# A change to a kernel

A Trainium2 kernel in raw Bass for eight cores. Each change is traced through the code before it is run; then its result is given, and at the end why.

## The inputs

The reference program's inputs, by name, type and shape, before any split over the cores:

~~~text
L0_attn_x: float32 [16, 2048, 1024]
L0_attn_ln1_w: float32 [1024]
L0_attn_ln1_b: float32 [1024]
L0_attn_in_proj_w: float32 [4256, 1024]
L0_attn_conv_w: float32 [2176, 4]
L0_attn_conv_b: float32 [2176]
L0_attn_dt_bias: float32 [32]
L0_attn_A_log: float32 [32]
L0_attn_D: float32 [32]
L0_attn_norm_w: float32 [2048]
L0_attn_out_proj_w: float32 [1024, 2048]
L0_attn_ln2_w: float32 [1024]
L0_attn_ln2_b: float32 [1024]
L0_attn_mlp_w1: float32 [4096, 1024]
L0_attn_mlp_b1: float32 [4096]
L0_attn_mlp_w2: float32 [1024, 4096]
L0_attn_mlp_b2: float32 [1024]
L0_ffn_W1: float32 [1024, 4096]
L0_ffn_b1: float32 [4096]
L0_ffn_quantum_phases: float32 [4096]
L0_ffn_quantum_weights_real: float32 [4096]
L0_ffn_quantum_weights_imag: float32 [4096]
L0_ffn_W2: float32 [4096, 1024]
L0_ffn_b2: float32 [1024]
~~~

## The kernel

This version passes the check below. Parts that the changes do not touch are left out, as marked.

~~~python
import math
import numpy as np
import concourse.bass as bass
import concourse.mybir as mybir
from concourse.bass_utils import run_bass_kernel_spmd
F32 = mybir.dt.float32
F16 = mybir.dt.float16
AF = mybir.ActivationFunctionType
ALU = mybir.AluOpType
D = 1024
DI = 2048
NPAIR = 16
DFF = 4096
LSEQ = 2048
T = 4096
TT = 512
NT = T // TT
EPS = 1e-5
NCORE = 8
NCH = 35
XW = 516
NSLOT = 5
KC = 32
KD = 40
MASKED = -30000.0
PI_HI = 3.140625
PI_LO = math.pi - 3.140625
RND = 12582912.0
PCOL = {}
# ... lines 30 to 35 left out
NPRM = _c
class Sem:
    def __init__(self, handle, name):
        self.h = handle
        self.name = name
        self.n = 0
class Prog:
    def __init__(self, nc):
        self.nc = nc
        self.q = {e: [] for e in ("pe", "act", "dve", "pool", "sp")}
        self.own = {e: self.sem("s_" + e) for e in ("pe", "act", "dve", "pool")}
        self.met = {}
    def sem(self, name):
        return Sem(self.nc.alloc_semaphore(name), name)
    def emit(self, e, fn, after=(), sem=None, amt=1, mark=True):
        need = {}
        for tok in after:
            if tok is None:
                continue
            s, v = tok
            if v > self.met.get((e, s.name), 0):
                need[s.name] = (s, v) if s.name not in need or need[s.name][1] < v else need[s.name]
        for s, v in need.values():
            self.met[(e, s.name)] = v
        tok = None
        if sem is None and mark:
            sem = self.own[e]
        if sem is not None:
            sem.n += amt
            tok = (sem, sem.n)
        self.q[e].append((tuple(need.values()), fn, sem, amt))
        return tok
    def dma(self, e, out, in_, after, sem):
        return self.emit(e, lambda g: g.dma_start(out=out, in_=in_), after, sem, 16)
    def finalize(self, blk):
        def runner(name):
            def body(eng):
                for waits, fn, sem, amt in self.q[name]:
                    for s, v in waits:
                        eng.wait_ge(s.h, v)
                    if fn is not None:
                        ins = fn(eng)
                        if sem is not None:
                            ins.then_inc(sem.h, amt)
            return body
        blk.tensor(runner("pe"))
# ... lines 82 to 86 left out
    def __init__(self, items):
        self.items = items
        self.i = 0
        self.hold = [() for _ in items]
    def take(self):
        for _ in self.items:
            k = self.i
            self.i = (self.i + 1) % len(self.items)
            if self.hold[k] is not None:
                after = self.hold[k]
                self.hold[k] = None
                return k, self.items[k], after
        raise AssertionError("ring empty")
    def put(self, k, *toks):
        assert self.hold[k] is None
        self.hold[k] = toks
def build_program():
    nc = bass.Bass("TRN2", target_bir_lowering=False)
    dram = lambda n, sh, dt, k="Internal": nc.dram_tensor(n, sh, dt, kind=k).ap()
    xin = dram("xin", [128, 8 * T], F32, "ExternalInput")
# ... lines 107 to 122 left out
    B = Prog(nc)
    sb = lambda n, sh, dt: nc.alloc_sbuf_tensor(n, sh, dt)
    actb = sb("actb", [128, 32 * TT], F16)
    zx = sb("zx", [128, 16 * TT + 18 * XW], F16)
    X = [sb(f"X{i}", [128, 8 * TT], F16) for i in range(4)]
    H = [sb(f"H{i}", [128, 8 * TT], F16) for i in range(2)]
    wslot = [sb(f"w{i}", [128, 2048], F16) for i in range(NSLOT)]
    L = sb("L", [128, 4096], F16)
    R = [sb(f"R{i}", [128, 512], F16) for i in range(2)]
    RE = [sb(f"RE{i}", [128, 512], F16) for i in range(2)]
# ... lines 133 to 143 left out
    mean = sb("mean", [128, 512], F32)
    rs = sb("rs", [128, 512], F32)
    r12 = sb("r12", [128, 512], F32)
# ... lines 147 to 158 left out
    sbar = sb("sbar", [128, 18 * 4], F16)
    dAb = sb("dA", [128, 64], F32)
    pbank = [nc.alloc_psum_tensor(f"pb{i}", [128, 512], F32) for i in range(8)]
    pf = [p[:, :] for p in pbank]
    ph = [p[:, :].bitcast(F16) for p in pbank]
    dense = Ring([0, 1, 2, 3])
    dering = Ring([4, 5])
    tuy = Ring([6, 7])
    P = lambda n, c=0: prm[:, PCOL[n][0] + c:PCOL[n][0] + c + 1]
    PW = lambda n: prm[:, PCOL[n][0]:PCOL[n][0] + PCOL[n][1]]
    px = lambda i, w=32: prx[:, 32 * i:32 * i + w]
    sbias, Kc = px(0), px(1)
    pxa, pxb, pxc, pxd = (rms[:, 32 * i:32 * i + 32] for i in range(4))
    hb2 = prx[:, 64:72]
    epsc = prx[:, 72:73]
    eps2c = prx[:, 73:74]
    onec = prx[:, 74:75]
    Aneg = prx[:, 75:76]
    zeroc = prx[:, 76:77]
    zc = lambda i: zx[:, i * TT:(i + 1) * TT]
    XS0 = 16 * TT
    xrow = lambda c, a, b: zx[:, XS0 + c * XW + a:XS0 + c * XW + b]
    xdat = lambda c: xrow(c, 4, XW)
    xs_all = zx[:, XS0:XS0 + 18 * XW].rearrange("p (c t) -> p c t", c=18)
    ch = lambda t, c: t[:, c * TT:(c + 1) * TT]
    def mm(out, lhsT, rhs, start, stop, after=(), mark=False, tp=None):
        return B.emit("pe", lambda e: e.matmul(out, lhsT, rhs, start=start, stop=stop, tile_position=tp),
                      after, mark=mark)
    def tr(out, in_, iden, after=(), mark=False):
        return B.emit("pe", lambda e: e.transpose(out, in_, iden), after, mark=mark)
    def act(out, in_, func, after=(), bias=0.0, scale=1.0):
        if func == AF.Copy or (func in (AF.Square, AF.Exp, AF.Silu) and isinstance(bias, float)):
            return B.emit("act", lambda e: e.activation(out, in_, func, scale=scale), after)
        return B.emit("act", lambda e: e.activation(out, in_, func, bias=bias, scale=scale), after)
    def ts(out, in_, s1, s2, o0, o1=None, after=()):
        if o1 is None:
            return B.emit("dve", lambda e: e.tensor_scalar(out, in_, s1, None, o0), after)
        return B.emit("dve", lambda e: e.tensor_scalar(out, in_, s1, s2, o0, o1), after)
    def tt(out, a, b, op, after=()):
        return B.emit("dve", lambda e: e.tensor_tensor(out, a, b, op), after)
    def stt(out, a, s, b, o0, o1, after=()):
        return B.emit("dve", lambda e: e.scalar_tensor_tensor(out, a, s, b, o0, o1), after)
    def cp(out, in_, after=(), eng="dve"):
        return B.emit(eng, lambda e: e.tensor_copy(out, in_), after)
    def fill(out, v, after=(), eng="dve"):
        return B.emit(eng, lambda e: e.memset(out, v), after)
    agenda = {}
    state = {"pos": 0}
    def at(pos, fn, *args):
        assert pos > state["pos"], (pos, state["pos"])
        agenda.setdefault(pos, []).append((fn, args))
    def tick():
        state["pos"] += 1
        for fn, args in agenda.pop(state["pos"], ()):
            fn(*args)
    g_c = B.sem("g_c")
    y_c = B.sem("y_c")
    y_c2 = B.sem("y_c2")
    t_prm = B.dma("sp", prm[:, :], c_prm, (), y_c)
    t_cst = B.dma("sp", iden32[:, :], c_iden[0:64, 0:64], (), y_c2)
    B.dma("pool", iden16[:, :], c_iden, (), g_c)
    t_id16 = B.dma("pool", neg[:, :], c_low, (), g_c)
    xsem = [B.sem(f"x_ld{i}") for i in range(4)]
    xfree = [()] * 4
    tok = {}
    def load_x(key, t, src, slot):
        assert xfree[slot] is not None
        tok[key] = B.dma("pool", X[slot][:, :], src, xfree[slot], xsem[slot])
        xfree[slot] = None
    ttile = lambda d, t: d[:, t * 8 * TT:(t + 1) * 8 * TT]
    load_x(("x", 1, 0), 0, ttile(xin, 0), 0)
    v_ones = fill(ones16[:, :], 1.0)
    fill(epsc, EPS)
    fill(eps2c, EPS * EPS)
    fill(onec, 1.0)
    fill(zeroc, 0.0)
    t_zero = fill(carry[:, :], 0.0)
    fill(sbar[:, :], 0.0)
    for buf in [BT2] + dxb:
        fill(buf[:, :], 0.0)
    t = ts(pxa, PW("th"), 1.0 / math.pi, RND, ALU.mult, ALU.add, (t_prm,))
    t = ts(pxa, pxa, -RND, None, ALU.add, after=(t,))
    t = stt(pxb, pxa, -PI_HI, PW("th"), ALU.mult, ALU.add, (t,))
    t = stt(pxb, pxa, -PI_LO, pxb, ALU.mult, ALU.add, (t,))
    t_r = t
    a1 = act(pxc, pxb, AF.Sin, (t_r,), scale=0.5)
# ... lines 245 to 254 left out
    t_prep = ts(hb2, PW("b2"), 0.5, None, ALU.mult)
    NUNIT = {"f1": 16, "f2": 16, "ip": 18, "op": 8, "m1": 16, "m2": 16}
# ... lines 257 to 288 left out
    def load_unit(after):
        i = wstate["next"]
        if i >= len(units):
            return
        wstate["next"] += 1
        k, u = units[i]
        s = i % NSLOT
        cols = min(2048, wsrc[k].shape[1] - u * 2048)
        sl = wslot[s][:, 0:cols]
        part = slice(u * 2048, u * 2048 + cols)
        if (k, u) in incache:
            loaded[i] = B.dma("sp", sl, cache[k][:, part], tuple(after) + tuple(incache[(k, u)]), wsem[s])
        else:
            loaded[i] = B.dma("pool", sl, wsrc[k][:, part], after, wcsem[s])
            incache[(k, u)] = (B.dma("sp", cache[k][:, part], sl, (loaded[i],), wbsem[s]),)
    def unit(k, u):
        i = wstate["use"]
        assert units[i] == (k, u), (units[i], k, u)
        wstate["use"] += 1
        return wslot[i % NSLOT], loaded[i], i
    def unit_done(i, t_pe):
        k, u = units[i]
        after = [t_pe]
        if i < 32:
            after += list(incache[(k, u)])
        load_unit(after)
    for _ in range(NSLOT):
        load_unit(())
    load_x(("x", 1, 1), 1, ttile(xin, 1), 1)
    for k in range(2):
        fill(RE[k][:, :], 0.0, eng="pool")
        t = fill(R[k][:, :], 0.0, eng="pool")
        B.dma("pool", R[k][KC:KD, :], c_neg, (t,), g_c)
    t = fill(L[:, :], 0.0, eng="pool")
    t_ind = B.dma("pool", L[0:KD, :], c_ind, (t,), g_c)
    csem = [B.sem(f"cast{i}") for i in range(2)]
    cast_i = [0]
    def cast_job(k, a, b):
        s = csem[cast_i[0] % 2]
        cast_i[0] += 1
        t_c = B.dma("pool", cache[k][:, a:b], wsrc[k][:, a:b], ((s, s.n),) if s.n else (), s)
        for u in range(a // 2048, (b + 2047) // 2048):
            incache[(k, u)] = incache.get((k, u), ()) + (t_c,)
    jobs = []
    for k in ("ip", "m1", "m2"):
        tot = wsrc[k].shape[1]
        jobs += [(k, a, min(a + 4096, tot)) for a in range(0, tot, 4096)]
    for j, job in enumerate(jobs):
        at(700 + 65 * j, cast_job, *job)
    opst = Ring([0, 1])
    opsem = [B.sem(f"op_ld{i}") for i in range(2)]
    opwb = [B.sem(f"op_wb{i}") for i in range(2)]
    opo = {}
    def op_load(j):
        a = j * 512
        k, _, after = opst.take()
        t_l = B.dma("pool", exd[k][:, :], wsrc["op"][:, a:a + 512], after, opsem[k])
        opo[j] = (k, t_l)
    def op_scale(j):
        a = j * 512
        k, t_l = opo[j]
        kc0 = (a // 128) % 16
        nwb = prm[:, PCOL["nw"][0] + kc0:PCOL["nw"][0] + kc0 + 4].unsqueeze(2).to_broadcast([128, 4, 128])
        t_v = tt(Gb[k][:, 0:512].rearrange("p (k m) -> p k m", k=4),
                 exd[k][:, :].rearrange("p (k m) -> p k m", k=4), nwb, ALU.mult,
                 (t_l, (opwb[k], opwb[k].n) if opwb[k].n else None))
        opst.put(k, t_v)
        t_w = B.dma("pool", cache["op"][:, a:a + 512], Gb[k][:, 0:512], (t_v,), opwb[k])
        u = a // 2048
        incache[("op", u)] = incache.get(("op", u), ()) + (t_w,)
    for j in range(32):
        at(1100 + 40 * j, op_load, j)
        at(1120 + 40 * j, op_scale, j)
    sqr = Ring(sqb)
    lntr = Ring(lnt)
    cvr = Ring(cvb)
    tmpr = Ring(tmpb)
    xrr = Ring(xrb)
    hfree = [(), ()]
    def ln_stats(key, src, ready, pos, d, ring, lag):
        st = {}
        def sums(c):
            if c == 0:
                st["s"] = ring.take()
                st["q"] = ring.take()
            ks, bs, af = st["s"]
            st["ts"] = mm(pf[bs], ones16[:, :], ch(src, c), c == 0, c == 7,
                          (af if c == 0 else ()) + (tok[ready(c)], v_ones), mark=(c == 7))
            k, buf, af = sqr.take()
            st[c] = (k, buf, act(buf[:, :], ch(src, c), AF.Square, af + (tok[ready(c)],)))
        def squares(c):
            kq, bq, af = st["q"]
            k, buf, t_a = st[c]
            t_p = mm(pf[bq], ones16[:, :], buf[:, :], c == 0, c == 7,
                     (af if c == 0 else ()) + (t_a,), mark=True)
            sqr.put(k, t_p)
            st["tq"] = t_p
        for c in range(8):
            at(pos + c * d, sums, c)
            at(pos + c * d + lag, squares, c)
        def moments():
            ks, bs, _ = st["s"]
            kq, bq, _ = st["q"]
            af = lnfree["m"]
            t_m = ts(mean[:, :], pf[bs], 1.0 / D, None, ALU.mult, after=(st["ts"],) + af)
            ring.put(ks, t_m)
            k, buf, af = lntr.take()
            t_2 = tt(buf[:, :], mean[:, :], mean[:, :], ALU.mult, (t_m,) + af)
            t_v = stt(buf[:, :], pf[bq], 1.0 / D, buf[:, :], ALU.mult, ALU.subtract, (st["tq"], t_2))
            ring.put(kq, t_v)
            st["var"] = (k, buf, t_v)
        at(pos + 7 * d + lag + 1, moments)
        def roots(both):
            k, buf, t_v = st["var"]
            t_a = act(rs[:, :], buf[:, :], AF.Ln, (t_v, t_prep), bias=epsc)
            if both:
                t_b = act(r12[:, :], buf[:, :], AF.Ln, bias=eps2c, scale=1.0 + EPS)
            t_a2 = act(rs[:, :], rs[:, :], AF.Exp, (t_a,), scale=-0.5)
            lntr.put(k, t_a2)
            tok[key] = (t_a2,)
            if both:
                t_b2 = act(r12[:, :], r12[:, :], AF.Exp, (t_b,), scale=-0.5)
                tok[key] = (t_a2, t_b2)
        return roots
    lnfree = {"m": ()}
    def ln_apply(key, src, kind, hi, pos, d, aff=None):
        st = {}
        out = H[hi]
        def part(c):
            if c == 0:
                assert hfree[hi] is not None
                st["hf"] = hfree[hi]
                hfree[hi] = None
            if c < 8:
                k, buf, af = lntr.take()
                st[c] = (k, buf, tt(buf[:, :], ch(src, c), mean[:, :], ALU.subtract, af + tok[key]))
            if c > 0:
                k, buf, t_1 = st[c - 1]
                if kind == 0:
                    t_h = tt(ch(out, c - 1), buf[:, :], rs[:, :], ALU.mult, (t_1,) + st["hf"])
                    lntr.put(k, t_h)
                else:
                    if kind == 1:
                        t_u = tt(ch(src, c - 1), buf[:, :], rs[:, :], ALU.mult, (t_1,))
                        tok[(key, "u", c - 1)] = t_u
                    t_2 = tt(buf[:, :], buf[:, :], (r12 if kind == 1 else rs)[:, :], ALU.mult, (t_1,))
                    t_h = act(ch(out, c - 1), buf[:, :], AF.Identity, (t_2,) + st["hf"],
                              bias=P(aff + "b", c - 1), scale=P(aff + "w", c - 1))
                    lntr.put(k, t_h)
                tok[(key, "h", c - 1)] = t_h
            if c == 8:
                lnfree["m"] = (t_h, t_1) if kind == 0 else (t_2,)
        for c in range(9):
            at(pos + c * d, part, c)
    strm = vtrm = cvr
    stsem = [B.sem(f"st{i}") for i in range(4)]
    osem = [B.sem(f"xo{i}") for i in range(2)]
    x2sem = [B.sem(f"x2_{i}") for i in range(2)]
    def f_phase(stage, tiles):
        pend = []
        def relu(item):
            ti, fc, k, buf, t_v = item
            dst = (actb[:, :], zx[:, 0:32 * TT])[ti][:, fc * TT:(fc + 1) * TT]
            t_r = ts(dst, buf[:, :], P("b1", fc), 0.0, ALU.add, ALU.max, (t_v,))
            vtrm.put(k, t_r)
            tok[("act", ti, fc)] = t_r
        for fc in range(32):
            if fc % 2 == 0:
                wb, t_w, ui = unit("f1", fc // 2)
            for ti, tl in enumerate(tiles):
                hi = f_h[(stage, tl)]
                kb, bk, af = dense.take()
                for kc in range(8):
                    o = (fc % 2) * 1024 + kc * 128
                    t_pe = mm(pf[bk], wb[:, o:o + 128], ch(H[hi], kc), kc == 0, kc == 7,
                              (af + (t_w,) if kc == 0 else ()) + (tok[(("lnf", stage, tl), "h", kc)],),
                              mark=(kc == 7))
                    tick()
                if fc == 31:
                    hfree[hi] = (t_pe,)
                ks, sbuf, af = strm.take()
                t_s = act(sbuf[:, :], pf[bk], AF.Sin, af + (t_pe, t_prep), bias=sbias[:, fc:fc + 1], scale=0.1)
                kv, vbuf, af = vtrm.take()
                t_v = stt(vbuf[:, :], sbuf[:, :], Kc[:, fc:fc + 1], pf[bk], ALU.mult, ALU.add, af + (t_s,))
                strm.put(ks, t_v)
                dense.put(kb, t_v)
                if pend:
                    relu(pend.pop())
                pend.append((ti, fc, kv, vbuf, t_v))
            if fc % 2 == 1:
                unit_done(ui, t_pe)
        relu(pend.pop())
        for dc in range(8):
            ua = unit("f2", 2 * dc)
            ub = unit("f2", 2 * dc + 1)
            for ti, tl in enumerate(tiles):
                src = (actb[:, :], zx[:, 0:32 * TT])[ti]
                kb, bk, af = dense.take()
                for kc in range(32):
                    wb, t_w, ui = (ua, ub)[kc // 16]
                    o = (kc % 16) * 128
                    t_pe = mm(pf[bk], wb[:, o:o + 128], src[:, kc * TT:(kc + 1) * TT], kc == 0, kc == 31,
                              (af if kc == 0 else ()) + (t_w, tok[("act", ti, kc)]),
                              mark=(kc in (15, 31)))
                    tick()
# ... lines 494 to 501 left out
                if stage == 1:
                    t_v = tt(ch(X[slot], dc), tb[:, :], ch(X[slot], dc), ALU.add, (t_a,))
                    tmpr.put(kt, t_v)
                    if dc == 7:
                        tok[("xd1", tl)] = B.dma("pool", ttile(xd1, tl), X[slot][:, :], (t_v,), stsem[slot])
                        xfree[slot] = (tok[("xd1", tl)],)
                else:
                    t_v = tt(tb[:, :], tb[:, :], ch(X[slot], dc), ALU.add, (t_a,))
                    o = tl * 8 * TT + dc * TT
                    t_o = B.dma("pool", xout[:, o:o + TT], tb[:, :], (t_v,), osem[kt])
                    tmpr.put(kt, t_o)
                    if dc == 7:
                        xfree[slot] = (t_v,)
        ipt["opdone"] = sdone["pe"] = (t_pe,)
    f_h = {}
    f_x = lambda stage, tl: (0, 1, 2, 3, 0, 1, 2, 1)[tl] if stage == 1 else (tl + 3) % 4
    m_x = lambda p: (p + 3) % 4
    def ln_f(stage, tl, hi, pos, apos, d=6, da=6, ring=tuy):
        f_h[(stage, tl)] = hi
        slot = f_x(stage, tl)
        key = ("lnf", stage, tl)
        roots = ln_stats(key, X[slot], lambda c: ("x", stage, tl), pos, d, ring, 9)
        at(pos + 7 * d + 22, roots, False)
        ln_apply(key, X[slot], 0, hi, apos, da)
    sdone = {"pe": (), "dve": (), "act": ()}
    scsem = B.sem("scr_st")
    llsem = B.sem("scr_ld")
    ipt = {}
    def ip_phase(p):
        for g in range(NCH):
# ... lines 532 to 534 left out
            for kc in range(8):
                o = (g % 2) * 1024 + kc * 128
                t_pe = mm(pf[bk], wb[:, o:o + 128], ch(H[1], kc), kc == 0, kc == 7,
                          (af + (t_w,) if kc == 0 else ()) + (tok[(("lnm", p), "h", kc)],),
                          mark=(kc == 7))
                tick()
            if g % 2 == 1 or g == NCH - 1:
                unit_done(ui, t_pe)
            if g == 0:
                t_e = ts(exd[0][0:64, :], pf[bk][0:64, :], P("dtb")[0:64, :], 80.0, ALU.add, ALU.min,
                         (t_pe,) + sdone["act"])
                ipt["dtr"] = t_e
            elif g == 1 or g == 2 or g % 2 == 1:
                c = 15 + g if g in (1, 2) else (g - 3) // 2
                t_e = act(xdat(c), pf[bk], AF.Copy, (t_pe,) + sdone["dve"])
                ipt[("raw", c)] = t_e
            else:
                t_e = act(zc((g - 4) // 2), pf[bk], AF.Silu, (t_pe,) + ipt["opdone"])
                ipt[("z", (g - 4) // 2)] = t_e
            dense.put(kb, t_e)
        hfree[1] = (t_pe,)
    def conv_pair(ca, cb, pos):
        st = {}
        def taps0():
            for c in (ca, cb):
                k, buf, af = cvr.take()
                t_a = act(buf[:, :], xrow(c, 1, 513), AF.Copy, af + (ipt["tail"], ipt[("raw", c)]), scale=P("cw", c * 4))
                st[c] = (k, buf, t_a)
                ipt[("tailout", c)] = cp(sbar[:, c * 4:c * 4 + 3], xrow(c, 513, 516), (ipt[("raw", c)], ipt["tail"]), "pool")
        def taps():
            for j in range(1, 4):
                for c in (ca, cb):
                    k, buf, t_1 = st[c]
                    st[c] = (k, buf, stt(buf[:, :], xrow(c, 1 + j, 513 + j), P("cw", c * 4 + j), buf[:, :],
                                         ALU.mult, ALU.add, (t_1,)))
        def out():
            for c in (ca, cb):
                k, buf, t_1 = st[c]
                t_a = act(xdat(c), buf[:, :], AF.Silu, (t_1, ipt[("tailout", c)]), bias=P("cb", c))
                cvr.put(k, t_a)
                ipt[("xs", c)] = t_a
        at(pos, taps0)
        at(pos + 5, taps)
        at(pos + 26, out)
    def ip_side(p):
        i0 = start[("IP", p)]
        def begin():
            if p % 4 == 0:
                ipt["tail"] = fill(xs_all[:, :, 1:4], 0.0, sdone["pe"] + sdone["dve"])
                if p > 0:
                    t_c = fill(carry[:, :], 0.0, sdone["pe"] + tuple(tok[("carry", i)] for i in range(NPAIR)))
                    for i in range(NPAIR):
                        tok[("carry", i)] = t_c
            else:
                ipt["tail"] = cp(xs_all[:, :, 1:4], sbar[:, :].rearrange("p (c t) -> p c t", c=18)[:, :, 0:3],
                                 sdone["pe"] + sdone["dve"] + (ipt[("tailout", 15)],))
        at(i0 + 1, begin)
        conv_pair(16, 17, i0 + 27)
        for j in range(8):
            conv_pair(2 * j, 2 * j + 1, i0 + 53 + 32 * j)
        dtv, wv, cum = exd[0], exd[1], exd[2]
        hi16 = Gb[0][0:64, 0:512]
        def softplus():
            t_a = act(dtv[0:64, :], dtv[0:64, :], AF.Exp, (ipt["dtr"],))
            ipt["dt"] = act(dtv[0:64, :], dtv[0:64, :], AF.Ln, (t_a,), bias=onec[0:64, :])
        def scans():
            t_a = ts(wv[0:64, :], dtv[0:64, :], Aneg[0:64, :], None, ALU.mult, after=(ipt["dt"],))
            for c in range(4):
                s = slice(c * 128, (c + 1) * 128)
                t_s = B.emit("dve", lambda e, s=s: e.tensor_tensor_scan(
                    cum[0:64, s], wv[0:64, s], zeroc[0:64, :].to_broadcast([64, 128]), 0.0, ALU.add, ALU.add), (t_a,))
            t_h = cp(hi16, cum[0:64, :], (t_s, incache[("op", 7)][-1], incache[("op", 7)][-2]) + sdone["pe"])
            c3 = cum[0:64, :].rearrange("p (c t) -> p c t", c=4)
            ipt["cq"] = tt(wv[0:64, :].rearrange("p (c t) -> p c t", c=4),
# ... lines 609 to 616 left out
            for m in range(2):
                dst = L[KC + 4 * m:KC + 4 * m + 4, :].rearrange("c (k h s) -> c k h s", k=2, h=16)
                for k in range(2):
                    ipt["L"] = B.dma("pool", dst[:, k], src[m, :, k], (t_st, t_ind) + sdone["pe"], llsem)
        def decay():
            ipt["cqe"] = act(wv[0:64, :], wv[0:64, :], AF.Exp, (ipt["cq"],), scale=P("lo")[0:64, :])
        def weights():
            ipt["w"] = tt(wv[0:64, :], wv[0:64, :], dtv[0:64, :], ALU.mult, (ipt["cqe"], ipt["dt"]))
        def turn():
            k, bk, af = tuy.take()
            for c in range(4):
                t_p = tr(pf[bk][:, c * 64:(c + 1) * 64], wv[0:64, c * 128:(c + 1) * 128], iden32[0:64, 0:64],
                         af + (ipt["w"], t_cst), mark=(c == 3))
            ipt["tok"] = cp(tok_dt[:, :], pf[bk][:, 0:256], (t_p,) + sdone["dve"])
            tuy.put(k, ipt["tok"])
        def scores():
# ... lines 633 to 637 left out
            t_v = ts(Sm[:, :], pf[bk], 0.5, None, ALU.mult, after=(t_p,))
            tuy.put(k, t_v)
            ipt["Sm"] = t_v
            k, bk, af = tuy.take()
            for c in range(4):
                o = c * 128
                t_p = tr(ph[bk][:, o:o + 128], xrow(16, 4 + o, 132 + o), iden16[:, :], af + (t_id16,), mark=(c == 3))
            t_v = cp(BT2[:, :].rearrange("p (c x) -> p c x", c=4)[:, :, 0:64],
                     ph[bk][:, 0:512].rearrange("p (c x) -> p c x", c=4)[:, :, 0:64], (t_p,) + sdone["pe"])
            t_v = cp(BT2[:, :].rearrange("p (c x) -> p c x", c=4)[:, :, 128:192],
                     ph[bk][:, 0:512].rearrange("p (c x) -> p c x", c=4)[:, :, 64:128], (t_p,) + sdone["pe"])
            tuy.put(k, t_v)
            ipt["BT2"] = t_v
        at(i0 + 11, softplus)
        at(i0 + 24, scans)
        at(i0 + 44, decay)
        at(i0 + 54, weights)
        at(i0 + 92, turn)
        at(i0 + 108, scores)
    exr = Ring(exd)
    Gr = Ring(Gb)
    Er = Ring(Eb)
    dxr = Ring(dxb)
    dxwr = Ring(dxwb)
    hcr = Ring(hcb)
    ytr = Ring(ytb)
    def padded(buf):
        v = buf[:, :].rearrange("p (c x) -> p c x", c=4)
        return v.rearrange("p c (h f) -> p c h f", f=64)[:, :, 0:3:2, :]
    def ssd_side(p, base, S):
# ... lines 668 to 686 left out
        def decays(i):
            s = ps[i]
            s["ex"] = []
            for j in range(2):
# ... lines 691 to 699 left out
                s["ex"].append((ke, ex, t_a))
        def decay_in(i):
            s = ps[i]
            k, bk, af = dering.take()
            t_p = mm(pf[bk], L[:, i * 256 + 64:i * 256 + 192], RE[i // 8][:, :], True, True, af, mark=True)
            ke, eb, afe = Er.take()
            t_a = act(eb[:, :], pf[bk], AF.Exp, (t_p,) + afe)
            s["dA"] = act(dAb[:, 4 * i:4 * i + 4], pf[bk].rearrange("p (c t) -> p c t", c=4)[:, :, 127], AF.Exp)
            dering.put(k, s["dA"])
            s["E"] = (ke, eb, t_a)
        def gates(i):
            s = ps[i]
            kg, gb, afg = Gr.take()
            for j in range(2):
                ke, ex, t_a = s["ex"][j]
                s["G"] = stt(gb[:, j * 512:(j + 1) * 512], ex[:, :], 1.0, Sm[:, :], ALU.min, ALU.mult,
                             (t_a, ipt["Sm"]) + afg)
                exr.put(ke, s["G"])
            s["Gb"] = (kg, gb)
            ke, eb, t_a = s["E"]
            s["C"] = tt(eb[:, :], eb[:, :], xdat(17), ALU.mult, (t_a, ipt[("xs", 17)]))
        def update(i):
            s = ps[i]
            k, bk, af = tuy.take()
# ... lines 724 to 740 left out
            s["hc"] = kh
        def outputs(i):
            s = ps[i]
            k, bk, af = tuy.take()
# ... lines 745 to 762 left out
            s["y"] = (ky, yb, t_y)
        def gate(i):
            s = ps[i]
            ky, yb, t_y = s["y"]
            t_g = tt(zc(i), yb[:, :], zc(i), ALU.mult, (t_y, ipt[("z", i)]))
            ytr.put(ky)
            tok[("g", i)] = t_g
            if i == NPAIR - 1:
                sdone["dve"] = (t_g,)
                sdone["pe"] = ((B.own["pe"], B.own["pe"].n),)
                sdone["act"] = ((B.own["act"], B.own["act"].n), t_g)
        for i in range(NPAIR + 1):
            b = base + i * S
            if i < NPAIR:
                at(b, turn_x, i)
                at(b + 1, decays, i)
                at(b + 14, decay_in, i)
            if i > 0:
                at(b + 9, outputs, i - 1)
            if i < NPAIR:
                at(b + 15, gates, i)
            if i > 0:
                at(b + 13, gate, i - 1)
            if i < NPAIR:
                at(b + 16, update, i)
        return base + NPAIR * S + 13
    def rms_side(base, S, pos):
        st = {}
        def square(i):
            if i == 0:
                st["b"] = dense.take()
            k, buf, af = sqr.take()
            st[i] = (k, buf, act(buf[:, :], zc(i), AF.Square, af + (tok[("g", i)],)))
        def total(i):
            k, buf, t_a = st[i]
            kb, bk, af = st["b"]
            t_p = mm(pf[bk], ones16[:, :], buf[:, :], i == 0, i == NPAIR - 1, (af if i == 0 else ()) + (t_a,), mark=True)
            sqr.put(k, t_p)
            st["t"] = t_p
        q = pos
        for i in range(NPAIR):
            q = max(q + 8, base + (i + 1) * S + 17)
            at(q, square, i)
            at(q + 11, total, i)
        def root():
            kb, bk, _ = st["b"]
            t_a = act(rms[:, :], pf[bk], AF.Ln, (st["t"], t_prep), bias=epsc, scale=1.0 / DI)
            dense.put(kb, t_a)
            tok["rms"] = act(rms[:, :], rms[:, :], AF.Exp, (t_a,), scale=-0.5)
        at(q + 14, root)
        return q + 15
# ... lines 814 to 831 left out
    def m_phase(p):
        slot = m_x(p)
        for fc in range(32):
# ... lines 835 to 849 left out
        def fetch(dc):
            k, buf, af = xrr.take()
            o = p * 8 * TT + dc * TT
            xq[dc] = (k, buf, B.dma("pool", buf[:, :], xd1[:, o:o + TT], af + (tok[("xd1", p)],), xrsem[k]))
        fetch(0)
        for dc in range(8):
# ... lines 856 to 877 left out
            tok[("xd2", p)] = tok.get(("xd2", p), ()) + (t_s,)
        xfree[slot] = (t_1,)
    def x1_again(p):
        xfree_s = m_x(p)
        assert xfree[xfree_s] is not None
        tok[("x1", p)] = B.dma("pool", X[xfree_s][:, :], ttile(xd1, p), xfree[xfree_s] + (tok[("xd1", p)],), xsem[xfree_s])
        xfree[xfree_s] = None
    def x2_load(tl):
        s = f_x(2, tl)
        assert xfree[s] is not None
        tok[("x", 2, tl)] = B.dma("pool", X[s][:, :], ttile(xd2, tl), xfree[s] + tok[("xd2", tl)], xsem[s])
        xfree[s] = None
    def ln_m(p, pos, rpos, apos, d=5, da=9):
        key = ("lnm", p)
        roots = ln_stats(key, X[m_x(p)], lambda c: ("x1", p), pos, d, tuy, 5)
        at(rpos, roots, True)
        ln_apply(key, X[m_x(p)], 1, 1, apos, da, "ln1")
    lp = start[("F", 1, (0, 1))]
    f_h[(1, 0)], f_h[(1, 1)] = 0, 1
    for tl in (0, 1):
        key = ("lnf", 1, tl)
        roots = ln_stats(key, X[tl], lambda c, tl=tl: ("x", 1, tl), 1, 2, tuy, 3)
        at(30, roots, False)
        ln_apply(key, X[tl], 0, tl, 31, 1)
        for q in range(60):
            for fn, args in agenda.pop(q, ()):
                fn(*args)
    for nxt, prev, hs in (((2, 3), (0, 1), (0, 1)), ((4, 5), (2, 3), (0, 1))):
        b = start[("F", 1, prev)]
        for j, tl in enumerate(nxt):
            at(b + 200 + 100 * j, load_x, ("x", 1, tl), tl, ttile(xin, tl), tl % 4)
            ln_f(1, tl, hs[j], b + 530 + 150 * j, b + 620 + 150 * j)
    b = start[("F", 1, (4, 5))]
    at(b + 150, x1_again, 0)
    at(b + 250, load_x, ("x", 1, 6), 6, ttile(xin, 6), 2)
    ln_m(0, b + 525, b + 590, b + 600, da=8)
    ln_f(1, 6, 0, b + 700, b + 790)
    b = start[("IP", 0)]
    at(b + 10, load_x, ("x", 1, 7), 7, ttile(xin, 7), 1)
    b = start[("F", 1, (6,))]
    ln_f(1, 7, 0, b + 300, b + 390, da=9, ring=dense)
    b = start[("F", 1, (7,))]
    at(b + 10, x1_again, 1)
    for p in range(NT):
        ip_side(p)
        mlike = ("F", 1, (7,)) if p == 0 else ("M", p - 1)
        b = start[mlike]
        if p == 0:
            base, S = start[("F", 1, (6,))] + 6, 56
        else:
            base, S = b + 6, 27
        ssd_side(p, base, S)
        q = rms_side(base, S, b + 262)
        o = start[("OP", p)]
        if p + 1 < NT:
            if p > 0:
                at(b + 20, x1_again, p + 1)
            ln_m(p + 1, b + 452, max(q + 1, b + 509), o + 3, d=6)
        else:
            f_h[(2, 0)] = 1
            at(b + 20, x2_load, 0)
            roots = ln_stats(("lnf", 2, 0), X[f_x(2, 0)], lambda c: ("x", 2, 0), b + 452, 6, tuy, 5)
            at(max(q + 1, b + 509), roots, False)
            ln_apply(("lnf", 2, 0), X[f_x(2, 0)], 0, 1, o + 3, 9)
        nx = o + 128
        key = ("ln2", p)
        st8 = ln_stats(key, X[m_x(p)], lambda c, p=p: ("v", p, c), o + 31, 16, dering, 9)
        at(nx + 34, st8, False)
        ln_apply(key, X[m_x(p)], 2, 0, nx + 40, 8, "ln2")
    b = start[("M", 7)]
    at(b + 5, x2_load, 1)
    at(b + 10, x2_load, 2)
    ln_f(2, 1, 1, b + 60, b + 130, da=9)
    ln_f(2, 2, 0, b + 300, b + 380, da=9)
    for nxt, prev in (((3, 4), (1, 2)), ((5, 6), (3, 4))):
        b = start[("F", 2, prev)]
        for j, tl in enumerate(nxt):
            at(b + 100 + 20 * j, x2_load, tl)
            ln_f(2, tl, 1 - j, b + 530 + 150 * j, b + 620 + 150 * j)
    b = start[("F", 2, (5, 6))]
    at(b + 100, x2_load, 7)
    ln_f(2, 7, 1, b + 530, b + 620)
    for phs in phases:
        assert state["pos"] == start[phs], (phs, state["pos"], start[phs])
# ... lines 962 to 974 left out
def pack_w(wm):
    nk = wm.shape[0] // 128
    nm = wm.shape[1] // 128
    return np.ascontiguousarray(wm.reshape(nk, 128, nm, 128).transpose(1, 2, 0, 3).reshape(128, -1), dtype=np.float32)
def fm_vec(v, nch):
    return np.asarray(v, np.float32).reshape(nch, 128).T
def make_inputs(I):
    f = lambda n: np.asarray(I[n], np.float32)
    wt = f("L0_attn_in_proj_w").T
    bcol, ccol, dcol = wt[:, 4096:4160], wt[:, 4160:4224], wt[:, 4224:4256]
    cols = [dcol[:, 0:16], dcol[:, 0:16], dcol[:, 16:32], dcol[:, 16:32]] * 2 + [bcol, bcol, ccol, ccol]
    for i in range(16):
        cols += [wt[:, 2048 + i * 128:2048 + (i + 1) * 128], wt[:, i * 128:(i + 1) * 128]]
    wip = np.concatenate(cols, 1)
    dup = lambda a: np.concatenate([a[0:2048], a[2048:2112], a[2048:2112], a[2112:2176], a[2112:2176]], 0)
    cw = dup(f("L0_attn_conv_w"))
    cb = dup(f("L0_attn_conv_b"))
    prm = np.zeros((128, NPRM), np.float32)
    def put(n, a):
        o, wd = PCOL[n]
        prm[:, o:o + wd] = a
    for n, src, k in [("ln1w", "L0_attn_ln1_w", 8), ("ln1b", "L0_attn_ln1_b", 8), ("ln2w", "L0_attn_ln2_w", 8),
                      ("ln2b", "L0_attn_ln2_b", 8), ("b1", "L0_ffn_b1", 32), ("b2", "L0_ffn_b2", 8),
                      ("th", "L0_ffn_quantum_phases", 32), ("wr", "L0_ffn_quantum_weights_real", 32),
# ... lines 999 to 1004 left out
    twice = lambda v: np.tile(np.concatenate([v[0:16], v[0:16], v[16:32], v[16:32]], 0), (2, 1))
# ... lines 1006 to 1031 left out
def unpack_out(res):
    outs = []
    for c in range(NCORE):
        o = np.asarray(res[c]["xout"]).reshape(128, NT, 8, TT).transpose(1, 3, 2, 0)
        outs.append(o.reshape(2, LSEQ, D))
    return np.concatenate(outs, 0).astype(np.float32)
def kernel(**inputs):
    in_maps = make_inputs(inputs)
    nc = build_program()
    res = run_bass_kernel_spmd(nc, in_maps, core_ids=list(range(NCORE)))
    return unpack_out(res.results)
~~~

## The check

Each version is built for the chip and then run in the instruction-level simulator with its race detector on. The run must end, and the outputs must be finite and agree with the reference within bounds. A version can fail by a data race, a semaphore race, a deadlock, NaN or inf, wrong values, a read of memory that it has not written, or a refusal by the build. The simulator fills memory that was never written with NaN and refuses most reads of bytes that still belong to an earlier tile.

## Change 1, to the kernel above

~~~diff
--- before.py
+++ after.py
@@ -162,8 +162,8 @@
     pf = [p[:, :] for p in pbank]
     ph = [p[:, :].bitcast(F16) for p in pbank]
     dense = Ring([0, 1, 2, 3])
-    dering = Ring([4, 5])
-    tuy = Ring([6, 7])
+    dering = Ring([4, 5, 6])
+    tuy = Ring([7])
     P = lambda n, c=0: prm[:, PCOL[n][0] + c:PCOL[n][0] + c + 1]
     PW = lambda n: prm[:, PCOL[n][0]:PCOL[n][0] + PCOL[n][1]]
     px = lambda i, w=32: prx[:, 32 * i:32 * i + w]
@@ -226,7 +226,12 @@
         tok[key] = B.dma("pool", X[slot][:, :], src, xfree[slot], xsem[slot])
         xfree[slot] = None
     ttile = lambda d, t: d[:, t * 8 * TT:(t + 1) * 8 * TT]
-    load_x(("x", 1, 0), 0, ttile(xin, 0), 0)
+    stage = [actb[:, i * 8192:(i + 1) * 8192].bitcast(F32) for i in range(2)]
+    xst = [B.sem(f"x_st{i}") for i in range(8)]
+    t_xst = {}
+    for tl in range(2):
+        for c in range(8):
+            t_xst[(tl, c)] = B.dma("sp", ch(stage[tl], c), ch(ttile(xin, tl), c), (), xst[c])
     v_ones = fill(ones16[:, :], 1.0)
     fill(epsc, EPS)
     fill(eps2c, EPS * EPS)
@@ -314,7 +319,6 @@
         load_unit(after)
     for _ in range(NSLOT):
         load_unit(())
-    load_x(("x", 1, 1), 1, ttile(xin, 1), 1)
     for k in range(2):
         fill(RE[k][:, :], 0.0, eng="pool")
         t = fill(R[k][:, :], 0.0, eng="pool")
@@ -334,7 +338,7 @@
         tot = wsrc[k].shape[1]
         jobs += [(k, a, min(a + 4096, tot)) for a in range(0, tot, 4096)]
     for j, job in enumerate(jobs):
-        at(700 + 65 * j, cast_job, *job)
+        at(1030 + 140 * j, cast_job, *job)
     opst = Ring([0, 1])
     opsem = [B.sem(f"op_ld{i}") for i in range(2)]
     opwb = [B.sem(f"op_wb{i}") for i in range(2)]
@@ -357,8 +361,8 @@
         u = a // 2048
         incache[("op", u)] = incache.get(("op", u), ()) + (t_w,)
     for j in range(32):
-        at(1100 + 40 * j, op_load, j)
-        at(1120 + 40 * j, op_scale, j)
+        at(1100 + 55 * j, op_load, j)
+        at(1130 + 55 * j, op_scale, j)
     sqr = Ring(sqb)
     lntr = Ring(lnt)
     cvr = Ring(cvb)
@@ -389,28 +393,24 @@
         def moments():
             ks, bs, _ = st["s"]
             kq, bq, _ = st["q"]
-            af = lnfree["m"]
-            t_m = ts(mean[:, :], pf[bs], 1.0 / D, None, ALU.mult, after=(st["ts"],) + af)
+            t_m = ts(mean[:, :], pf[bs], 1.0 / D, None, ALU.mult, after=(st["ts"],) + lnfree["m"])
             ring.put(ks, t_m)
-            k, buf, af = lntr.take()
-            t_2 = tt(buf[:, :], mean[:, :], mean[:, :], ALU.mult, (t_m,) + af)
-            t_v = stt(buf[:, :], pf[bq], 1.0 / D, buf[:, :], ALU.mult, ALU.subtract, (st["tq"], t_2))
+            t_2 = tt(r12[:, :], mean[:, :], mean[:, :], ALU.mult, (t_m,) + lnfree["r"])
+            t_v = stt(r12[:, :], pf[bq], 1.0 / D, r12[:, :], ALU.mult, ALU.subtract, (st["tq"], t_2))
             ring.put(kq, t_v)
-            st["var"] = (k, buf, t_v)
+            st["var"] = t_v
         at(pos + 7 * d + lag + 1, moments)
         def roots(both):
-            k, buf, t_v = st["var"]
-            t_a = act(rs[:, :], buf[:, :], AF.Ln, (t_v, t_prep), bias=epsc)
+            t_a = act(rs[:, :], r12[:, :], AF.Ln, (st["var"], t_prep) + lnfree["m"], bias=epsc)
+            t_b = act(r12[:, :], r12[:, :], AF.Ln, bias=eps2c, scale=1.0 + EPS) if both else None
+            t_a = act(rs[:, :], rs[:, :], AF.Exp, (t_a,), scale=-0.5)
+            lnfree["r"] = (t_a,)
+            tok[key] = (t_a,)
             if both:
-                t_b = act(r12[:, :], buf[:, :], AF.Ln, bias=eps2c, scale=1.0 + EPS)
-            t_a2 = act(rs[:, :], rs[:, :], AF.Exp, (t_a,), scale=-0.5)
-            lntr.put(k, t_a2)
-            tok[key] = (t_a2,)
-            if both:
-                t_b2 = act(r12[:, :], r12[:, :], AF.Exp, (t_b,), scale=-0.5)
-                tok[key] = (t_a2, t_b2)
+                t_b = act(r12[:, :], r12[:, :], AF.Exp, (t_b,), scale=-0.5)
+                tok[key] = (t_a, t_b)
         return roots
-    lnfree = {"m": ()}
+    lnfree = {"m": (), "r": ()}
     def ln_apply(key, src, kind, hi, pos, d, aff=None):
         st = {}
         out = H[hi]
@@ -425,19 +425,19 @@
             if c > 0:
                 k, buf, t_1 = st[c - 1]
                 if kind == 0:
-                    t_h = tt(ch(out, c - 1), buf[:, :], rs[:, :], ALU.mult, (t_1,) + st["hf"])
+                    t_2 = t_h = tt(ch(out, c - 1), buf[:, :], rs[:, :], ALU.mult, (t_1,) + st["hf"])
                     lntr.put(k, t_h)
                 else:
-                    if kind == 1:
-                        t_u = tt(ch(src, c - 1), buf[:, :], rs[:, :], ALU.mult, (t_1,))
-                        tok[(key, "u", c - 1)] = t_u
-                    t_2 = tt(buf[:, :], buf[:, :], (r12 if kind == 1 else rs)[:, :], ALU.mult, (t_1,))
+                    t_2 = tt(buf[:, :], buf[:, :], (r12 if kind == 1 else rs)[:, :], ALU.mult, (t_1, st.get("u")))
                     t_h = act(ch(out, c - 1), buf[:, :], AF.Identity, (t_2,) + st["hf"],
                               bias=P(aff + "b", c - 1), scale=P(aff + "w", c - 1))
                     lntr.put(k, t_h)
                 tok[(key, "h", c - 1)] = t_h
+            if kind == 1 and c < 8:
+                k, buf, t_1 = st[c]
+                st["u"] = tok[(key, "u", c)] = tt(ch(src, c), buf[:, :], rs[:, :], ALU.mult, (t_1,))
             if c == 8:
-                lnfree["m"] = (t_h, t_1) if kind == 0 else (t_2,)
+                lnfree["m"] = (t_2,)
         for c in range(9):
             at(pos + c * d, part, c)
     strm = vtrm = cvr
@@ -452,10 +452,12 @@
             t_r = ts(dst, buf[:, :], P("b1", fc), 0.0, ALU.add, ALU.max, (t_v,))
             vtrm.put(k, t_r)
             tok[("act", ti, fc)] = t_r
-        for fc in range(32):
-            if fc % 2 == 0:
-                wb, t_w, ui = unit("f1", fc // 2)
-            for ti, tl in enumerate(tiles):
+        uu = {}
+        last = len(tiles) - 1
+        for fc, ti, tl in ((4 * q + j, ti, tl) for q in range(8) for ti, tl in enumerate(tiles) for j in range(4)):
+                if fc // 2 not in uu:
+                    uu[fc // 2] = unit("f1", fc // 2)
+                wb, t_w, ui = uu[fc // 2]
                 hi = f_h[(stage, tl)]
                 kb, bk, af = dense.take()
                 for kc in range(8):
@@ -475,8 +477,8 @@
                 if pend:
                     relu(pend.pop())
                 pend.append((ti, fc, kv, vbuf, t_v))
-            if fc % 2 == 1:
-                unit_done(ui, t_pe)
+                if ti == last and fc % 2 == 1:
+                    unit_done(ui, t_pe)
         relu(pend.pop())
         for dc in range(8):
             ua = unit("f2", 2 * dc)
@@ -516,7 +518,7 @@
     f_h = {}
     f_x = lambda stage, tl: (0, 1, 2, 3, 0, 1, 2, 1)[tl] if stage == 1 else (tl + 3) % 4
     m_x = lambda p: (p + 3) % 4
-    def ln_f(stage, tl, hi, pos, apos, d=6, da=6, ring=tuy):
+    def ln_f(stage, tl, hi, pos, apos, d=6, da=6, ring=dering):
         f_h[(stage, tl)] = hi
         slot = f_x(stage, tl)
         key = ("lnf", stage, tl)
@@ -544,13 +546,13 @@
                 t_e = ts(exd[0][0:64, :], pf[bk][0:64, :], P("dtb")[0:64, :], 80.0, ALU.add, ALU.min,
                          (t_pe,) + sdone["act"])
                 ipt["dtr"] = t_e
-            elif g == 1 or g == 2 or g % 2 == 1:
-                c = 15 + g if g in (1, 2) else (g - 3) // 2
+            elif g < 19:
+                c = 15 + g if g in (1, 2) else g - 3
                 t_e = act(xdat(c), pf[bk], AF.Copy, (t_pe,) + sdone["dve"])
                 ipt[("raw", c)] = t_e
             else:
-                t_e = act(zc((g - 4) // 2), pf[bk], AF.Silu, (t_pe,) + ipt["opdone"])
-                ipt[("z", (g - 4) // 2)] = t_e
+                t_e = act(zc(g - 19), pf[bk], AF.Silu, (t_pe,) + ipt["opdone"])
+                ipt[("z", g - 19)] = t_e
             dense.put(kb, t_e)
         hfree[1] = (t_pe,)
     def conv_pair(ca, cb, pos):
@@ -558,7 +560,8 @@
         def taps0():
             for c in (ca, cb):
                 k, buf, af = cvr.take()
-                t_a = act(buf[:, :], xrow(c, 1, 513), AF.Copy, af + (ipt["tail"], ipt[("raw", c)]), scale=P("cw", c * 4))
+                t_a = B.emit("pool", lambda e, o=buf[:, :], i=xrow(c, 1, 513), k=P("cw", c * 4): e.tensor_scalar(
+                    o, i, k, None, ALU.mult), af + (ipt["tail"], ipt[("raw", c)], t_prm))
                 st[c] = (k, buf, t_a)
                 ipt[("tailout", c)] = cp(sbar[:, c * 4:c * 4 + 3], xrow(c, 513, 516), (ipt[("raw", c)], ipt["tail"]), "pool")
         def taps():
@@ -574,8 +577,8 @@
                 cvr.put(k, t_a)
                 ipt[("xs", c)] = t_a
         at(pos, taps0)
-        at(pos + 5, taps)
-        at(pos + 26, out)
+        at(pos + 8, taps)
+        at(pos + 32, out)
     def ip_side(p):
         i0 = start[("IP", p)]
         def begin():
@@ -589,9 +592,9 @@
                 ipt["tail"] = cp(xs_all[:, :, 1:4], sbar[:, :].rearrange("p (c t) -> p c t", c=18)[:, :, 0:3],
                                  sdone["pe"] + sdone["dve"] + (ipt[("tailout", 15)],))
         at(i0 + 1, begin)
-        conv_pair(16, 17, i0 + 27)
+        conv_pair(16, 17, i0 + 36)
         for j in range(8):
-            conv_pair(2 * j, 2 * j + 1, i0 + 53 + 32 * j)
+            conv_pair(2 * j, 2 * j + 1, i0 + 80 + 26 * j)
         dtv, wv, cum = exd[0], exd[1], exd[2]
         hi16 = Gb[0][0:64, 0:512]
         def softplus():
@@ -649,10 +652,10 @@
             tuy.put(k, t_v)
             ipt["BT2"] = t_v
         at(i0 + 11, softplus)
-        at(i0 + 24, scans)
-        at(i0 + 44, decay)
-        at(i0 + 54, weights)
-        at(i0 + 92, turn)
+        at(i0 + 22, scans)
+        at(i0 + 60, decay)
+        at(i0 + 72, weights)
+        at(i0 + 95, turn)
         at(i0 + 108, scores)
     exr = Ring(exd)
     Gr = Ring(Gb)
@@ -776,15 +779,15 @@
             if i < NPAIR:
                 at(b, turn_x, i)
                 at(b + 1, decays, i)
-                at(b + 14, decay_in, i)
+                at(b + 2, decay_in, i)
             if i > 0:
-                at(b + 9, outputs, i - 1)
+                at(b + 10, outputs, i - 1)
             if i < NPAIR:
-                at(b + 15, gates, i)
+                at(b + 17, gates, i)
             if i > 0:
-                at(b + 13, gate, i - 1)
+                at(b + 14, gate, i - 1)
             if i < NPAIR:
-                at(b + 16, update, i)
+                at(b + 19, update, i)
         return base + NPAIR * S + 13
     def rms_side(base, S, pos):
         st = {}
@@ -889,14 +892,17 @@
         xfree[s] = None
     def ln_m(p, pos, rpos, apos, d=5, da=9):
         key = ("lnm", p)
-        roots = ln_stats(key, X[m_x(p)], lambda c: ("x1", p), pos, d, tuy, 5)
+        roots = ln_stats(key, X[m_x(p)], lambda c: ("x1", p), pos, d, dering, 9)
         at(rpos, roots, True)
         ln_apply(key, X[m_x(p)], 1, 1, apos, da, "ln1")
     lp = start[("F", 1, (0, 1))]
     f_h[(1, 0)], f_h[(1, 1)] = 0, 1
     for tl in (0, 1):
+        for c in range(8):
+            tok[("x0", tl, c)] = act(ch(X[tl], c), ch(stage[tl], c), AF.Copy, (t_xst[(tl, c)],))
+        xfree[tl] = None
         key = ("lnf", 1, tl)
-        roots = ln_stats(key, X[tl], lambda c, tl=tl: ("x", 1, tl), 1, 2, tuy, 3)
+        roots = ln_stats(key, X[tl], lambda c, tl=tl: ("x0", tl, c), 1, 2, dering, 3)
         at(30, roots, False)
         ln_apply(key, X[tl], 0, tl, 31, 1)
         for q in range(60):
@@ -918,6 +924,7 @@
     ln_f(1, 7, 0, b + 300, b + 390, da=9, ring=dense)
     b = start[("F", 1, (7,))]
     at(b + 10, x1_again, 1)
+    ln_m(1, b + 440, b + 500, start[("OP", 0)] + 3)
     for p in range(NT):
         ip_side(p)
         mlike = ("F", 1, (7,)) if p == 0 else ("M", p - 1)
@@ -929,21 +936,20 @@
         ssd_side(p, base, S)
         q = rms_side(base, S, b + 262)
         o = start[("OP", p)]
-        if p + 1 < NT:
-            if p > 0:
-                at(b + 20, x1_again, p + 1)
-            ln_m(p + 1, b + 452, max(q + 1, b + 509), o + 3, d=6)
-        else:
+        if 0 < p < NT - 1:
+            at(start[("M", p - 2)] + 20 if p > 1 else start[("OP", 0)] + 5, x1_again, p + 1)
+            ln_m(p + 1, start[("IP", p)] + 170, b + 425, b + 438, d=6)
+        elif p == NT - 1:
             f_h[(2, 0)] = 1
-            at(b + 20, x2_load, 0)
-            roots = ln_stats(("lnf", 2, 0), X[f_x(2, 0)], lambda c: ("x", 2, 0), b + 452, 6, tuy, 5)
-            at(max(q + 1, b + 509), roots, False)
-            ln_apply(("lnf", 2, 0), X[f_x(2, 0)], 0, 1, o + 3, 9)
+            at(start[("M", p - 2)] + 20, x2_load, 0)
+            roots = ln_stats(("lnf", 2, 0), X[f_x(2, 0)], lambda c: ("x", 2, 0), start[("IP", p)] + 170, 6, dering, 9)
+            at(b + 425, roots, False)
+            ln_apply(("lnf", 2, 0), X[f_x(2, 0)], 0, 1, b + 438, 9)
         nx = o + 128
         key = ("ln2", p)
-        st8 = ln_stats(key, X[m_x(p)], lambda c, p=p: ("v", p, c), o + 31, 16, dering, 9)
+        st8 = ln_stats(key, X[m_x(p)], lambda c, p=p: ("v", p, c), o + 26, 16, dering, 9)
         at(nx + 34, st8, False)
-        ln_apply(key, X[m_x(p)], 2, 0, nx + 40, 8, "ln2")
+        ln_apply(key, X[m_x(p)], 2, 0, nx + 66, 11, "ln2")
     b = start[("M", 7)]
     at(b + 5, x2_load, 1)
     at(b + 10, x2_load, 2)
@@ -983,9 +989,7 @@
     wt = f("L0_attn_in_proj_w").T
     bcol, ccol, dcol = wt[:, 4096:4160], wt[:, 4160:4224], wt[:, 4224:4256]
     cols = [dcol[:, 0:16], dcol[:, 0:16], dcol[:, 16:32], dcol[:, 16:32]] * 2 + [bcol, bcol, ccol, ccol]
-    for i in range(16):
-        cols += [wt[:, 2048 + i * 128:2048 + (i + 1) * 128], wt[:, i * 128:(i + 1) * 128]]
-    wip = np.concatenate(cols, 1)
+    wip = np.concatenate(cols + [wt[:, 2048:4096], wt[:, 0:2048]], 1)
     dup = lambda a: np.concatenate([a[0:2048], a[2048:2112], a[2048:2112], a[2112:2176], a[2112:2176]], 0)
     cw = dup(f("L0_attn_conv_w"))
     cb = dup(f("L0_attn_conv_b"))
~~~

### Trace

1. Hunks in order.
 - Bank rings: `dering` gets 4, 5, 6 and `tuy` keeps only 7.
 - The first two x loads become 16 `sp` DMAs into fp32 views of `actb`, on eight semaphores `xst[c]`.
 - `cast_job`, `op_load` and `op_scale` positions move.
 - `ln_stats` holds its variance in `r12` and adds `lnfree["r"]`. `ln_apply` moves the "u" product earlier.
 - `f_phase` runs blocks of four fc per tile.
 - `ln_f` and `ln_m` use `dering`. The `ip_phase` columns are reordered, with `wip` to match.
 - `taps0` moves to `pool`, and conv, scan and SSD positions move.
 - ACT copies fill X[0] and X[1]. The positions of `ln_m`, `x1_again`, `x2_load` and ln2 move.

2. Rings. Does `dering` run out? `ln_stats` holds two banks. For p≥1, `ln_m(p+1)` starts at IP(p)+170 and its moments run at +170+42+9+1 = +222. The previous ln2 returned its banks at IP(p)+20, and SSD starts only at M(p-1)+6. The three uses are disjoint. For p=0, SSD ends near F7+404 and `ln_m(1)` starts at F7+440. `turn` and `scores` each put bank 7 back before another take. The take and put pairs of `turn_x`, `update` and `outputs` are partly left out, so holding across ticks cannot be judged there.

3. Staging space. `actb` has 32*512 = 16384 fp16 columns. Each view takes 8192 of them, which is 4096 fp32 columns or eight chunks of 512. It fits, and fp32 to fp16 Copy on ACT is legal. Could a relu overwrite staged bytes before they are read? The relu waits `t_v`, which waits `t_s`, an ACT token counted after all 16 copies. ACT is strict FIFO, so this closes.

4. Staging semaphores. The lines are `xst = [B.sem(f"x_st{i}") for i in range(8)]` and `t_xst[(tl, c)] = B.dma("sp", ..., (), xst[c])` with tl outer and c inner. By hand:
 - tl=0, c=0: token (xst[0], 16). tl=0, c=7: (xst[7], 16).
 - tl=1, c=0: no wait, token (xst[0], 32). tl=1, c=7: (xst[7], 32).
 Each semaphore therefore gets two DMAs with an empty `after`.

5. Who waits on 16? `tok[("x0", tl, c)] = act(..., (t_xst[(tl, c)],))` with tl=0, c=0 makes ACT wait for xst[0] ≥ 16. Does anything hold the tile 1 DMA back until that wait is met? The `sp` entries between the two are only the other chunk DMAs, all without waits. Nothing ties tile 1's issue to the ACT wait or to tile 0's completion.

6. Does sharing the `sp` queue order the increments? The Trainium skill's DMA page says that a DMA's 16 is made of separate +1 writes from engines finishing independently, and that completion is not FIFO per issuing engine. It also warns that two DMAs in flight on one semaphore can satisfy a wait before the first has landed. With 128 partitions all 16 engines take part. Fifteen increments from tile 0 plus one from tile 1 reach 16 while one engine's share of chunk 0 is still missing. The wait for 16 can be met by different increments.

7. Do other shared semaphores here avoid that? `xsem[slot]` is serialised by `xfree`, and `csem` waits on its own previous count. `t_prm` and `t_cst` have separate semaphores. `g_c` carries several loads; the early token `t_id16` is printed in `scores`, by which time the pool queue has passed the `t_ind` wait before a conv tap that feeds xs. That reader comes after every increment, whereas the new ACT waits come at kernel start. The finding stands.

8. `r12` as variance. `t_2` waits `t_m`, which waits `lnfree["m"]`, the final `t_2` of the last apply. With kind 1 that token waits `st["u"]` for c=7, so the rs reads are covered too. Does another norm intervene between moments and apply? ln2 of p-1 applies until IP(p)+154, before +222. `ln_m(p+1)` applies M+438 to M+510, and ln2's moments run at OP+148. No overlap.

9. The "u" move. Part c writes u(c) from buf(c). Part c+1 multiplies buf(c) in place by `r12` with `st.get("u")` in its waits, so the read of u(c) precedes the overwrite.

10. `f_phase`. At q=0, units 0 and 1 are opened at fc 0 and fc 2, and both are kept through ti=1. They close at fc 1 and fc 3 of the last tile. At q=7, units 14 and 15 do the same. Two of five slots are held and release order stays sequential, so each reload hits its own slot.

11. Conv buffers. Pair j=1 starts at 106 and pair j=0 leaves at 112, so four `cvr` buffers are held. The allocation is left out, but the old schedule held pair 7 from 277 to 303 while F6's second fc at tick 296 held three more, which makes five. Four is therefore covered. The pool tap waits raw, tail and `t_prm`; the first stt waits the pool token.

12. Column order. Raw c = g-3 for g=3..18 gives 0..15, and z = g-19 for 19..34 gives 0..15; `wip` now places columns 2048:4096, then 0:2048. Pair 7 needs g=18, ended at tick 152, and starts at 262.

13. Positions. The last `op_scale` is at 1130+55*31 = 2835, before IP0 at 3072. The last cast is at 4390, before M0 at 4784. `x1_again(5)` at M2+20 uses slot 0, freed by M1. `decay_in(i)` now precedes `outputs(i-1)` and needs a second `Eb` buffer; that allocation is left out, so it stays open.

14. Weighing. Buffers, norm tokens and columns close on printed lines. The unseen `Eb` count and the bank 7 holds are open without evidence of a fault. The shared `xst[c]` is printed in full, is met by ACT's first staged read, and is unordered on every schedule. The forecast is a semaphore race on `x_st0` to `x_st7`: the wait for 16 can be satisfied partly by tile 1's DMA.

Verdict before the run: it fails with a semaphore race (chance of passing: 17 in 100).

### Result

The version failed with a semaphore race.

~~~text
SemaphoreRace: Activation (I-23143) waits for semaphore $111 x_st0 >= 16, which can be met by SP (I-38469) (incremented it to 16) and also by SP (I-38477) (incremented it to 32): on hardware the wait may pass after either.
~~~

## Trying a fix

Steps 4 to 6 found it. ACT's `x_st0 >= 16` is the copy of tile 0, chunk 0; SP I-38469 is that chunk's DMA and I-38477, eight later, is tile 1's. A repair needs one semaphore per chunk DMA, which keeps all 16 loads free of waits.

~~~diff
--- before.py
+++ after.py
@@ -228,9 +228,9 @@
     ttile = lambda d, t: d[:, t * 8 * TT:(t + 1) * 8 * TT]
     stage = [actb[:, i * 8192:(i + 1) * 8192].bitcast(F32) for i in range(2)]
-    xst = [B.sem(f"x_st{i}") for i in range(8)]
+    xst = [B.sem(f"x_st{i}") for i in range(16)]
     t_xst = {}
     for tl in range(2):
         for c in range(8):
-            t_xst[(tl, c)] = B.dma("sp", ch(stage[tl], c), ch(ttile(xin, tl), c), (), xst[c])
+            t_xst[(tl, c)] = B.dma("sp", ch(stage[tl], c), ch(ttile(xin, tl), c), (), xst[8 * tl + c])
     v_ones = fill(ones16[:, :], 1.0)
     fill(epsc, EPS)
~~~

Each of `x_st0` to `x_st15` now gets one increment of 16 from one DMA, so each ACT wait has a single source. Eight more semaphores are allocated; `x_st0` is number 111 and the later printed ones are few dozens, so the 256 should hold. What could still show is a fault the race hid: the `Eb` buffer count with the earlier `decay_in`, or the bank 7 holds in left-out lines. A pass is more likely than not. Chance of passing: 80 in 100.

The patched version passed the check.

The pass confirms that one semaphore per chunk DMA removes the race, and that the open `Eb` and bank 7 questions hide no fault the check finds; the patched version was not run on a chip. This cures the fault and gives up no overlap, only eight more semaphores. "A repair needs" is too strong: a wait before tile 1's DMAs would also do. "Few dozens" is a guess: printed lines after `x_st` allocate sixteen, others are left out.

## Why change 1 failed

The rule is on the Trainium skill's page on DMA: a semaphore's 16 is a sum over engines that finish independently, so with two DMAs in flight on one semaphore the first one's count does not show that its data landed. Before the change, `load_x` gave each slot its own `xsem[slot]` and made a reload wait `xfree[slot]`. On a chip ACT could copy stale staging bytes into `X[0]`; that corruption was not run.

The trace in hindsight. Steps 4 to 6 decided it and hold. The recounts hold too: 222 for the moments, 2835 for the last `op_scale`, 4390 for the last cast and 4784 for M0. Step 11 inferred the `cvr` size from the old schedule, and steps 2 and 13 left the bank 7 holds and the `Eb` count open because lines are left out. Step 7's order for `g_c` also rests on a wait for `xs` in the left-out lines of `scores`. The patched version keeps those schedules and passes, which settles these doubts for the build and the simulator only.

To carry over. When a change splits a load into several DMAs over an array of semaphores, count the DMAs per semaphore over all loops. If two can be in flight together, a wait for the first one's count proves nothing about which data landed.
